# A change to a kernel

A Trainium2 kernel in raw Bass. Each change is traced through the code before it is run; then its result is given, and at the end why.

## The inputs

From the reference program:

~~~python
kernel_name = 'mk_lm_tower_d2_tok_ids256_r4_1a3ced'
~~~

The reference program's inputs, by name, type and shape:

~~~text
x: int32 [8, 512]
L0_tok_emb_byte: float32 [64, 64]
L0_tok_hash_tables: float32 [4, 1024, 64]
L0_tok_Wq: float32 [64, 64]
L0_tok_bq: float32 [64]
L0_tok_conv_w: float32 [64, 1, 4]
L0_tok_conv_b: float32 [64]
L0_tok_Win: float32 [132, 128]
L0_tok_b_in: float32 [128]
L0_tok_Wg: float32 [128, 32]
L0_tok_bg: float32 [32]
L0_tok_Wi: float32 [128, 32]
L0_tok_bi: float32 [32]
L0_tok_Wo: float32 [32, 128]
L0_tok_bo: float32 [128]
L0_tok_ln_g: float32 [128]
L0_tok_ln_b: float32 [128]
L0_tok_mlp_w: float32 [3, 128, 128]
L0_tok_mlp_b: float32 [3, 128]
L0_tok_Wout: float32 [128, 64]
L0_tok_bout: float32 [64]
L0_attn_Wq: float32 [64, 64]
L0_attn_bq: float32 [64]
L0_attn_Wk: float32 [64, 64]
L0_attn_bk: float32 [64]
L0_attn_Wv: float32 [64, 64]
L0_attn_bv: float32 [64]
L0_attn_Wo: float32 [64, 64]
L0_attn_bo: float32 [64]
L0_attn_shift_logits: float32 [4, 4]
L0_attn_alibi_slope: float32 [4]
L0_ffn_W1: float32 [64, 256]
L0_ffn_b1: float32 [256]
L0_ffn_Wg: float32 [256, 8]
L0_ffn_bg: float32 [8]
L0_ffn_Wd: float32 [8, 256, 64]
L0_ffn_bd: float32 [8, 64]
L1_attn_Wqkv: float32 [64, 1536]
L1_attn_bqkv: float32 [1536]
L1_attn_W0: float32 [512, 64]
L1_attn_b0: float32 [64]
L1_ffn_Wq_pk: float32 [64, 512]
L1_ffn_pk_keys: float32 [2, 64, 8, 32]
L1_ffn_Wq: float32 [64, 512]
L1_ffn_keys_table: float32 [32768, 64]
L1_ffn_values_table: float32 [32768, 64]
L1_ffn_Wo: float32 [512, 64]
~~~

## The kernel

This version passes the check below. Parts that the changes do not touch are left out, as marked.

~~~python
from contextlib import ExitStack
import concourse.bass as bass
from concourse import mybir
F32 = mybir.dt.float32
BF16 = mybir.dt.bfloat16
I32 = mybir.dt.int32
U32 = mybir.dt.uint32
ALU = mybir.AluOpType
ACT = mybir.ActivationFunctionType
AX = mybir.AxisListType
P = 128
D = 64
B, T = 8, 512
NTOK = B * T
TT = T // P
# ... lines 16 to 18 left out
        self.eng, self.sem, self.n = eng, sem, 0
    def did(self, ins):
        ins.then_inc(self.sem, 1)
        self.n += 1
        return self.n
    def wait(self, n=None):
        self.eng.wait_ge(self.sem, self.n if n is None else n)
# ... lines 26 to 32 left out
def bc(ap, axis, n):
    a = ap.unsqueeze(axis)
    shape = list(a.shape)
    shape[axis] = n
    return a.broadcast_to(shape)
# ... lines 38 to 44 left out
def ln_apply(dve, s, xn, x, moments, std):
    s.did(dve.reciprocal(std[:, :], std[:, :]))
    s.wait()
    for t in range(TT):
        ins = dve.tensor_scalar(xn[:, t, :], x[:, t, :], moments[:, t, 0:1], std[:, t:t + 1], ALU.subtract, ALU.mult)
# ... lines 50 to 81 left out
def tower_tok(nc, w, x, xpad, h_out):
    with ExitStack() as ctx:
        def sb(name, shape, dt=F32):
            return ctx.enter_context(nc.sbuf_tensor("tok_" + name, shape, dt))
# ... lines 86 to 88 left out
        def sem(name):
            sems.append(ctx.enter_context(nc.semaphore("tok_" + name)))
            return sems[-1]
# ... lines 92 to 116 left out
        ident = sb("ident", [P, P])
# ... lines 118 to 209 left out
        R = range(2)
# ... lines 211 to 246 left out
        S = {n: sem(n) for n in names.split()}
# ... lines 248 to 251 left out
        with nc.Block() as block:
            @block.sync
            def _(sp):
# ... lines 255 to 263 left out
                def store(p):
                    for b, q, k in of_pair(p):
                        sp.wait_ge(S["h_ready"], q + 1)
                        sp.dma_start(h_out[q * T:(q + 1) * T, :].rearrange("(t p) d -> p t d", p=P), h_tok[b][:, :, :]).then_inc(stored[b], 16)
# ... lines 268 to 287 left out
            def _(dve):
# ... lines 289 to 326 left out
                def convolution(p):
                    for b, q, k in of_pair(p):
# ... lines 329 to 332 left out
                        for n in range(1, KC):
                            s.wait()
                            ins = dve.scalar_tensor_tensor(conv[k][n % 2][:, :], featT[k][:, n:n + T], conv_w[:, n:n + 1], conv[k][(n + 1) % 2][:, :], ALU.mult, ALU.add)
# ... lines 336 to 540 left out
    return sum(adds_both(k) for k in range(g))
def shifted_attention(nc, w, h_in, h_out):
    with ExitStack() as ctx:
        def sb(name, shape, dt=F32):
            return ctx.enter_context(nc.sbuf_tensor("at0_" + name, shape, dt))
# ... lines 546 to 548 left out
        def sem(name):
            sems.append(ctx.enter_context(nc.semaphore("at0_" + name)))
            return sems[-1]
        R = range(2)
# ... lines 553 to 562 left out
        ident = sb("ident", [P, P])
# ... lines 564 to 600 left out
        S = {n: sem(n) for n in names.split()}
# ... lines 602 to 661 left out
        with nc.Block() as block:
# ... lines 663 to 843 left out
            def _(pe):
# ... lines 845 to 899 left out
                def values(g):
# ... lines 901 to 943 left out
def experts_and_projection(nc, w, w1_, h_in, h_out, qkvT):
    with ExitStack() as ctx:
        def sb(name, shape, dt=F32):
            return ctx.enter_context(nc.sbuf_tensor("exp_" + name, shape, dt))
# ... lines 948 to 950 left out
        def sem(name):
            sems.append(ctx.enter_context(nc.semaphore("exp_" + name)))
            return sems[-1]
        R = range(2)
# ... lines 955 to 966 left out
        ident = sb("ident", [P, P])
# ... lines 968 to 980 left out
        best = sb("best", [P, TT])
# ... lines 982 to 988 left out
        ps_r = [ps(f"ps_r{k}") for k in range(3)]
# ... lines 990 to 993 left out
        S = {n: sem(n) for n in names.split()}
# ... lines 995 to 1054 left out
        with nc.Block() as block:
# ... lines 1056 to 1206 left out
            def _(pe):
                for name, banks in (("T_used", 1), ("hid_ready", HC0), ("y_used", 2), ("rows_dve", 1), ("rows_act", 2)):
                    pe.sem_inc(S[name], banks)
# ... lines 1210 to 1215 left out
                def rows_of(k, f):
                    for c in range(3):
# ... lines 1218 to 1221 left out
                        pe.matmul(ps_r[c][:, :], wqkv[:, c, f, :], ynT[:, :], start=True, stop=True).then_inc(S["rows_ps"], 1)
# ... lines 1223 to 1254 left out
HEADS2, NKEYS, DKEY, TOPK = 8, 64, 32, 16
NKV = NKEYS * NKEYS
GROUPS = 2 * HEADS2
LOW = -3.0e38
MASKED = -1.0e30
RUNS, _a = [], 0
while _a < TOPK:
    _n = TOPK // (_a + 1)
    _e = _a
    while _e < TOPK and TOPK // (_e + 1) == _n:
        _e += 1
    RUNS.append((_a, _e, _n))
# ... lines 1267 to 1274 stand in the diff
NTILES = B * TT
ALL = NTILES * HEADS2
LAG = HEADS2 + 3
FIRST_STEP, LAST_STEP = -TT * HEADS2, ALL + LAG + 3
def steps():
    for g in range(FIRST_STEP, LAST_STEP):
        yield g, g // HEADS2, g % HEADS2
def front_bank():
    order = []
    for slot in range(-TT, NTILES):
        if 0 <= slot + 3 < NTILES:
            order += [("sim0", slot + 3), ("sim1", slot + 3), ("q", slot + 3)]
        if 0 <= slot + TT < NTILES:
            order.append(("xn", slot + TT))
    return {one: n for n, one in enumerate(order)}
def transposed_bank():
    order = []
    for g, slot, h in steps():
        w = g - LAG
        if h == 1 and 0 <= slot - 1 < NTILES:
            order.append(("keys", slot - 1))
        if 0 <= w - 1 < ALL:
            order.append(("prob", w - 1))
        if w >= 10 and w % HEADS2 == 2:
            order += [("out", w // HEADS2 - 1), ("y", w // HEADS2 - 1)]
# ... lines 1300 to 1306 stand in the diff
            return ctx.enter_context(nc.sbuf_tensor("sq_" + name, shape, dt))
        def ps(name):
            return ctx.enter_context(nc.psum_tensor("sq_" + name, [P, 512], F32))
        sems = []
        def sem(name):
            sems.append(ctx.enter_context(nc.semaphore("sq_" + name)))
            return sems[-1]
        R = range(2)
        ident = sb("ident", [P, P])
# ... lines 1316 to 1333 left out
        head_base = sb("head_base", [P, HEADS2])
        number = sb("number", [P, NKEYS])
        cand_id = number[:, 0:CANDS]
        code_of_rank = sb("code_of_rank", [P, TOPK])
        sim = [sb(f"sim{b}", [P, GROUPS, NKEYS]) for b in R]
        sim_rest = sb("sim_rest", [P, GROUPS, NKEYS])
        tops = sb("tops", [P, 2, 2, HEADS2, TOPK])
        top_at = sb("top_at", [P, GROUPS, TOPK], U32)
        cands = sb("cands", [P, 2, HEADS2, CANDS])
        cand_rest = sb("cand_rest", [P, HEADS2, CANDS])
        best = sb("best", [P, HEADS2, TOPK])
        best_at = sb("best_at", [P, HEADS2, TOPK], U32)
        best_at_f = sb("best_at_f", [P, HEADS2, TOPK])
        scratch = sb("scratch", [P, 2 * TOPK * CANDS])
# ... lines 1348 to 1367 stand in the diff
        future = sb("future", [P, P])
        wo = sb("wo", [P, PAIRS, D])
# ... lines 1370 to 1377 left out
        ps_z = ps("ps_z")
        ps_r = ps("ps_r")
# ... lines 1380 to 1383 left out
        ps_o = ps("ps_o")
        loaded, gp_made, dve_made, pe_made, zeroed = sem("loaded"), sem("gp_made"), sem("dve_made"), sem("pe_made"), sem("zeroed")
# ... lines 1386 to 1396 stand in the diff
            src = qkvT[:, :, q * T:(q + 1) * T].rearrange("f p t -> p f t")
            sp.dma_start(d_q[q % 2][:, :, :], src).then_inc(S["d_q_in"], 16)
            sp.dma_start(d_x[q % 2][:, :, :], h_in[q * T:(q + 1) * T, :].rearrange("(t p) d -> p t d", p=P)).then_inc(S["d_q_in"], 16)
        def load_kv(sp, n):
            for m, dst in ((1, d_k), (2, d_v)):
                src = qkvT[:, :, m * NTOK + n * P:m * NTOK + (n + 1) * P].rearrange("f p t -> p f t")
                sp.dma_start(dst[n % 2][:, :, :], src).then_inc(d_kv_in[n % 2], 16)
        with nc.Block() as block:
            @block.sync
            def _(sp):
                for dst, src in ((wpkT, "Wq_pkT"), (keysT, "keysT")):
                    sp.dma_start(dst[:, :, :], w2[src]).then_inc(loaded, 16)
# ... lines 1409 to 1412 left out
                sp.dma_start(wq[:, :], w2["Wq"]).then_inc(loaded, 16)
                sp.dma_start(wo[:, :, :], w2["Wo"].rearrange("(f p) o -> p f o", p=P)).then_inc(loaded, 16)
# ... lines 1415 to 1421 left out
            def _(pool):
                pool.iota(row[0][:, 0, 0:HEADS2], [[NKV, HEADS2]], base=0, channel_multiplier=0).then_inc(gp_made, 1)
                pool.iota(row[1][:, 0:4, :].rearrange("p a b -> p (a b)"), [[1, NKEYS]], base=0, channel_multiplier=0).then_inc(gp_made, 1)
                pool.memset(ident[:, :], 0.0).then_inc(gp_made, 1)
# ... lines 1426 to 1441 left out
            def _(dve):
                dve.memset(w0[:, :, :], 0.0).then_inc(zeroed, 1)
                dve.memset(eps[:, :], EPS)
                for half in R:
# ... lines 1446 to 1452 stand in the diff
                for half in R:
                    dve.wait_ge(pe_made, half + 1)
                    dve.tensor_copy(wsim[:, half * 512:(half + 1) * 512], ps_f[0:D, :]).then_inc(dve_made, 1)
        with nc.Block() as block:
            @block.sync
            def _(sp):
# ... lines 1459 to 1474 stand in the diff
                    sp.wait_ge(y_stored[t], 16 * B)
            @block.gpsimd
            def _(pool):
                for half in range(2):
                    pool.memset(rows[half][:, :, :], 0.0).then_inc(S["spread_made"], 1)
                    pool.wait_ge(S["spread_made"], 3 * half + 1)
                    pool.affine_select(out=rows[half][:, :, :].rearrange("p b (j i) -> p b j i", i=NKEYS), in_=rows[half][:, :, :].rearrange("p b (j i) -> p b j i", i=NKEYS),
                                       compare_op=ALU.not_equal, fill=1.0, base=-NBLOCKS * half,
                                       pattern=[[-2, NBLOCKS // 2], [-1, 2], [0, NKEYS]], channel_multiplier=1).then_inc(S["spread_made"], 1)
                    pool.wait_ge(S["spread_made"], 3 * half + 2)
                    pool.affine_select(out=rows[half][:, :, :].rearrange("p b (j i) -> p b j i", i=NKEYS), in_=rows[half][:, :, :].rearrange("p b (j i) -> p b j i", i=NKEYS),
                                       compare_op=ALU.not_equal, fill=1.0, base=-NKEYS,
# ... lines 1487 to 1506 stand in the diff
                pe.sem_inc(S["d_vals_used"], 1)
                pe.sem_inc(S["f_used"], 1)
                pe.sem_inc(S["c_scores"], 1)
                pe.sem_inc(S["c_probs"], 2)
                pe.sem_inc(S["t_used"], 1)
                pe.sem_inc(S["o_used"], 1)
                pe.sem_inc(S["mix_used"], 1)
                def diagonal_scores(d):
                    n, h = divmod(d, HEADS1)
                    f = slice((h % 2) * D, (h % 2 + 1) * D)
# ... lines 1517 to 1519 left out
                        pe.wait_ge(d_kv_in[n % 2], 32 * (n // 2 + 1))
                    pe.wait_ge(S["d_exp"], d + 1)
# ... lines 1522 to 1529 stand in the diff
                    mm.then_inc(S["t_ps"], 1)
                def causal_scores(w):
                    tile, h = divmod(w, HEADS2)
                    t = tile % TT
                    f = slice((h % 2) * D, (h % 2 + 1) * D)
# ... lines 1535 to 1541 left out
                    pe.matmul(ps_c[:, own], ident[:, :], future[:, :], start=False, stop=True).then_inc(S["c_scores"], 1)
# ... lines 1543 to 1568 left out
                def mix(u):
                    v = gather_unit(u)
                    pe.wait_ge(S["mix_used"], v + 1)
                    pe.wait_ge(S["d_vals_used"], min(NTILES, u // HEADS2 + TT) + 1)
                    pe.wait_ge(S["rows_weighted"], v + 1)
                    slot = rows[v % GSLOTS]
                    for k in range(TOPK // 4):
                        mm = pe.matmul(ps_v[:, :], ident[:, :], slot[:, 4 * k:4 * k + 4, :].rearrange("p k c -> p (k c)"), start=(k == 0), stop=(k == TOPK // 4 - 1))
                    mm.then_inc(S["mix_ps"], 1)
                def front(tile, part):
                    x = xnT[:, tile % TT, :]
                    pe.wait_ge(S["f_used"], F_AT["sim0", tile] + part + 1)
# ... lines 1581 to 1590 left out
                        mm = pe.matmul(ps_f[:, 2 * f:2 * f + 2], d_prod[:, f, :], head_sum[:, :], start=True, stop=True)
                    mm.then_inc(S["d_dots"], 1)
# ... lines 1593 to 1599 stand in the diff
                    pe.wait_ge(S["f_used"], F_AT["xn", n] + 1)
                    pe.wait_ge(S["xn_ready"], n + 1)
                    pe.transpose(ps_f[0:D, 0:P], xn[:, :], ident[:, :]).then_inc(S["f_ps"], 1)
# ... lines 1603 to 1652 stand in the diff
                        causal_projection(w // HEADS2 - 1)
                    if d + 1 < ALL:
# ... lines 1655 to 1664 stand in the diff
                    act.wait_ge(S["d_q_in"], 32 * (q + 1))
# ... lines 1666 to 1685 left out
                def front(tile, part):
                    first = F_AT["sim0", tile]
                    act.wait_ge(S["f_ps"], first + part + 1)
                    if part < 2:
# ... lines 1690 to 1693 left out
                        if part == 1:
                            act.wait_ge(S["f_used"], first + 3)
                            act.sem_inc(S["sim_ready"], 1)
                    else:
# ... lines 1698 to 1703 left out
                        act.sem_inc(S["q_ready"], 1)
# ... lines 1705 to 1712 left out
                def dense_exponentials(c):
                    act.wait_ge(S["z_ready"], c + 1)
                    if c:
                        act.wait_ge(S["dense_ps"], c)
                    act.activation(dense_w[:, :, :].rearrange("p a b -> p (a b)"), ps_z[:, :], ACT.Exp).then_inc(S["e_ready"], 1)
                def weigh(u):
# ... lines 1719 to 1722 left out
                    act.wait_ge(gathered[v % GSLOTS], 16 * TOPK * (v // GSLOTS + 1))
                    slot = rows[v % GSLOTS]
                    for k in range(TOPK):
                        ins = act.activation(slot[:, k, :], slot[:, k, :], ACT.Copy, scale=weight[tile % 3][:, h, k:k + 1])
                    ins.then_inc(S["rows_weighted"], 1)
                for f in range(PAIRS):
                    scale_queries(0, f)
                for g, slot, h in steps():
                    d, w = g + UN, g - LAG
                    n = slot + TT
                    if d % UN in (16, 18, 20, 22) and d // UN + 1 < B:
                        scale_queries(d // UN + 1, (d % UN - 16) // 2)
                    if d < ALL:
                        diagonal_exponentials(d)
                    if 0 <= w < ALL:
                        causal_exponentials(w)
                    if h == 1 and 0 <= slot - 1 < NTILES:
                        keys(slot - 1)
                    if 0 <= w - 1 < ALL:
                        causal_transposed(w - 1)
# ... lines 1743 to 1749 stand in the diff
                        act.activation(weight[tile % 3][:, :, :], weight[tile % 3][:, :, :], ACT.Exp).then_inc(S["weight_exp"], 1)
                    if h == 7 and n < NTILES:
                        diagonal_tile(n)
# ... lines 1753 to 1760 stand in the diff
                dve.sem_inc(S["sim_used"], 2)
                def diagonal_unit(d):
                    n, h = divmod(d, HEADS1)
                    k = d % UN
                    dve.wait_ge(S["d_scores"], d + 1)
                    dve.tensor_reduce(d_negmax[:, k:k + 1], ps_d[:, :], AX.X, ALU.max, negate=True).then_inc(S["d_bias"], 1)
# ... lines 1767 to 1771 left out
                    if h == HEADS1 - 1:
# ... lines 1773 to 1775 left out
                        dve.tensor_tensor(d_attn[:, units], ps_f[:, 0:HEADS1], d_negmax[:, units], ALU.add).then_inc(S["d_pre"], 1)
                def diagonal_tile(n):
# ... lines 1778 to 1786 left out
                    dve.wait_ge(S["d_vals"], n + 1)
                    dve.tensor_tensor(weighted[:, :, :], ps_v[:, :].rearrange("p (h o) -> p h o", o=D), bc(d_attn[:, units], 2, D), ALU.mult).then_inc(S["d_vals_used"], 1)
# ... lines 1789 to 1791 left out
                    dve.tensor_tensor(m, m, x, ALU.add).then_inc(S["mid_ready"], 1)
                    dve.wait_ge(S["mid_ready"], n + 1)
# ... lines 1794 to 1802 left out
                    dve.tensor_scalar(xn[:, :], m, moments[:, 0:1], std[:, 0:1], ALU.subtract, ALU.mult).then_inc(S["xn_ready"], 1)
                def best8(groups, values, at, source, rest):
                    for g in groups:
                        ins = dve.max(values(g)[:, 0:8], source[:, g, :])
                    s.did(ins)
                    s.wait()
                    for g in groups:
                        dve.match_replace(rest[:, g, :], values(g)[:, 0:8], source[:, g, :], LOW)
                        ins = dve.max_index(at[:, g, 0:8], values(g)[:, 0:8], source[:, g, :])
                    s.did(ins)
                def next8(groups, values, at, rest):
                    s.wait()
                    for g in groups:
                        ins = dve.max(values(g)[:, 8:16], rest[:, g, :])
                    s.did(ins)
                    s.wait()
                    for g in groups:
                        ins = dve.max_index(at[:, g, 8:16], values(g)[:, 8:16], rest[:, g, :])
# ... lines 1821 to 1825 left out
                def candidates():
# ... lines 1827 to 1830 left out
                    at = 0
                    for a0, a1, nb in RUNS:
                        na = a1 - a0
                        first = tops[:, 0, :, :, a0:a1].rearrange("p v h a -> p (v h) a")
                        second = tops[:, 1, :, :, 0:nb].rearrange("p v h b -> p (v h) b")
                        ins = dve.tensor_tensor(
                            cands[:, :, :, at:at + na * nb].rearrange("p v h (a b) -> p (v h) a b", b=nb),
                            bc(first, 3, nb), bc(second, 2, na), ALU.add)
                        at += na * nb
# ... lines 1840 to 1898 stand in the diff
                        dve.tensor_copy(to, ps).then_inc(S["dense_used"], 1)
                    else:
                        dve.wait_ge(S["dense_used"], c)
                        dve.tensor_tensor(to, to, ps, ALU.add).then_inc(S["dense_used"], 1)
# ... lines 1903 to 1909 stand in the diff
                        dve.wait_ge(S["sim_ready"], tile + 1)
                    if piece < 4:
                        best8(range(4 * piece, 4 * piece + 4), top, top_at, sim[tile % 2], sim_rest)
                    elif piece in (4, 5):
                        next8(range(8 * (piece - 4), 8 * (piece - 3)), top, top_at, sim_rest)
                    elif piece == 6:
                        candidates()
                    elif piece in (7, 8):
                        best8(range(4 * (piece - 7), 4 * (piece - 6)), best_of, best_at, cands[:, 0], cand_rest)
                    elif piece == 9:
                        next8(range(HEADS2), best_of, best_at, cand_rest)
# ... lines 1921 to 1942 stand in the diff
                        s.did(dve.reciprocal(wsum[:, :], wsum[:, :]))
                        s.wait()
                        dve.tensor_tensor(weight[b][:, :, :], weight[b][:, :, :], bc(wsum[:, :], 2, TOPK), ALU.mult).then_inc(S["weight_ready"], 1)
                def store_mix(u):
                    tile, h = divmod(u, HEADS2)
                    dve.wait_ge(S["mix_ps"], gather_unit(u) + 1)
                    dve.tensor_reduce(kv[tile // TT % 2][:, tile % TT, :, h, :], ps_v[:, :].rearrange("p (k m c) -> p m c k", k=4, m=2), AX.X, ALU.add).then_inc(S["mix_used"], 1)
                def causal_max(w):
                    k = w % UN
                    dve.wait_ge(S["c_scores"], w + 2)
                    dve.tensor_reduce(c_negmax[:, k:k + 1], ps_c[:, 0:(k // HEADS2 + 1) * P], AX.X, ALU.max, negate=True).then_inc(S["c_max"], 1)
                def causal_normalise(tile):
# ... lines 1955 to 1958 left out
                    dve.tensor_tensor(out[tile % 2][:, :, :], ps_o[:, :].rearrange("p (h c) -> p h c", c=D), bc(c_inv[:, units], 2, D), ALU.mult).then_inc(S["o_used"], 1)
                def causal_tile(tile):
# ... lines 1961 to 1963 left out
                    dve.tensor_tensor(y[:, tile % TT, :], ps_t[:, 0:D], mid[:, tile % (2 * TT), :], ALU.add).then_inc(S["t_used"], 1)
# ... lines 1965 to 1990 stand in the diff
                        causal_tile(w // HEADS2 - 1)
                    if h == 7 and n < NTILES:
# ... lines 1993 to 1995 left out
LAID = (["x"] + ["L0_tok_" + n for n in (
    "emb_byteT hash_rows Wq bq conv_w conv_b Win b_in Wg bg Wi bi WoT bo ln_g ln_b mlp_w mlp_bT Wout bout").split()]
# ... lines 1998 to 2004 stand in the diff
    xpad = nc.dram_tensor("chars_padded", (B, WMAX + T), I32, kind="Internal").ap()
# ... lines 2006 to 2013 left out
def kernel(**inputs):
# ... lines 2015 to 2022 left out
    t["L0_tok_hash_rows"] = laid["L0_tok_hash_tables"].reshape(NW * HASH_MOD, E_TOK)
    for n in "qkvo":
        t[f"L0_attn_W{n}T"] = laid[f"L0_attn_W{n}"].T
    t["L1_attn_Wqkv_heads"] = laid["L1_attn_Wqkv"].reshape(D, 3, D, HEADS1).transpose(0, 1, 3, 2).reshape(D, -1)
    t["L1_attn_bqkv_heads"] = laid["L1_attn_bqkv"].reshape(3, D, HEADS1).transpose(0, 2, 1).reshape(-1)
    t["L1_attn_W0_heads"] = laid["L1_attn_W0"].reshape(D, HEADS1, D).transpose(1, 0, 2)
# ... lines 2029 to 2036 stand in the diff
        arrays["in_" + name] = v
# ... lines 2038 to 2041 left out
    return r["out_0"].reshape(B, T, D)
~~~

## The check

Each version is built for the chip and then run in the instruction-level simulator with its race detector on. The run must end, and the outputs must be finite and agree with the reference within bounds. A version can fail by a data race, a semaphore race, a deadlock, NaN or inf, wrong values, a read of memory that it has not written, or a refusal by the build. The simulator fills memory that was never written with NaN and refuses most reads of bytes that still belong to an earlier tile. The race detector takes semaphore waits and drains, with what follows from them, as order. Queue order serves between TensorE's matmuls and transposes, except in the row-tile case below; on another engine it does not order a compute instruction's write after an earlier compute instruction's read, whatever the distance. It also counts as data races, when nothing orders them, two engines on one PSUM bank and 32-partition quadrant, reads included; two matmuls from different row tiles of one tiling mode into one bank and quadrant; and two Pool instructions in which different Q7 cores both read or both write the same 16 partitions, the cores being counted from each operand's start partition. A wait on an engine's compute instruction covers its earlier compute instructions. Most reads of SBUF or PSUM bytes last written under another tensor's name are refused, padding included.

## Change 1, to the kernel above

~~~diff
--- before.py
+++ after.py
@@ -1267,8 +1267,12 @@
     _a = _e
 CANDS = sum((e - a) * n for a, e, n in RUNS)
 KV = 2 * D
-GSLOTS = 4
-DENSE = HEADS2 - 1
+GSLOTS = 5
+DENSE = (3, 7)
+ND = len(DENSE)
+GATHERED = [h for h in range(HEADS2) if h not in DENSE]
+NG = len(GATHERED)
+CHUNKS = 6
 NBLOCKS = NKV // P
 PER_STEP = NBLOCKS // HEADS2
 UN = TT * HEADS2
@@ -1300,7 +1304,7 @@
     return {one: n for n, one in enumerate(order)}
 F_AT, T_AT = front_bank(), transposed_bank()
 def gather_unit(u):
-    return u // HEADS2 * DENSE + u % HEADS2
+    return u // HEADS2 * NG + sum(h < u % HEADS2 for h in GATHERED)
 def sequence_pipeline(nc, w1, w2, qkvT, h_in, h_out):
     with ExitStack() as ctx:
         def sb(name, shape, dt=F32):
@@ -1348,20 +1352,20 @@
         is_cand = [scratch[:, k * TOPK * CANDS:(k + 1) * TOPK * CANDS].rearrange("p (k c) -> p k c", c=CANDS) for k in R]
         is_key = scratch[:, 0:TOPK * NKEYS].rearrange("p (k c) -> p k c", c=NKEYS)
         weighted = scratch[:, 0:HEADS1 * D].rearrange("p (h o) -> p h o", o=D)
-        split_rest = scratch[:, 0:P]
+        split_rest = scratch[:, 0:ND * P].rearrange("p (n t) -> p n t", t=P)
         row_f = sb("row_f", [P, HEADS2, TOPK])
         row = [sb(f"row{b}", [P, HEADS2, TOPK], I32) for b in range(3)]
         weight = [sb(f"weight{b}", [P, HEADS2, TOPK]) for b in range(3)]
         wsum = sb("wsum", [P, HEADS2])
         rows = [sb(f"rows{k}", [P, TOPK, KV]) for k in range(GSLOTS)]
         wpkT, keysT = rows[2][0:DKEY, :, 0:D], rows[3][0:DKEY, :, 0:NKEYS]
-        row_count = sb("row_count", [P, TOPK])
-        dense_rest = sb("dense_rest", [P, CANDS])
-        second_at = sb("second_at", [P, TOPK])
-        stack = [sb(f"stack{k}", [P, 2, 2, NKEYS]) for k in R]
-        stackT = sb("stackT", [P, 4, P], BF16)
+        row_count = sb("row_count", [P, ND, TOPK])
+        dense_rest = sb("dense_rest", [P, ND, CANDS])
+        kept_at = sb("kept_at", [P, ND, 2, TOPK])
+        stack = [sb(f"stack{k}", [P, ND, 2, 2, NKEYS]) for k in R]
+        stackT = sb("stackT", [P, ND, 4, P], BF16)
         spread = sb("spread", [P, NBLOCKS, P], BF16)
-        dense_table = sb("dense_table", [P, NBLOCKS, KV])
+        chunk = [sb(f"chunk{k}", [P, PER_STEP, KV]) for k in range(CHUNKS)]
         dense_w = sb("dense_w", [P, PER_STEP, P])
         qT = [sb(f"qT{b}", [P, PAIRS, T]) for b in R]
         kv = [sb(f"kv{b}", [P, TT, 2, HEADS2, D]) for b in R]
@@ -1386,11 +1390,12 @@
         names = ("d_q_in d_q_scaled d_scores d_bias d_exp d_prod_ready d_dots d_pre d_attn d_vals d_vals_used mid_ready "
                  "moments_ready std_ready xn_ready f_ps f_used sim_ready sim_used best_centred weight_exp row_ready "
                  "mix_used weight_ready rows_weighted mix_ps q_ready c_scores c_max c_probs t_ps t_used c_vals o_used "
-                 "table_in spread_made spread_kept stack_ready stack_ps stackT_ready z_ready e_ready dense_w_ready dense_ps dense_used "
+                 "spread_made spread_kept stack_ready stack_ps stackT_ready z_ready e_ready dense_w_ready dense_ps dense_used "
                  "dense_kv")
         S = {n: sem(n) for n in names.split()}
         y_stored = [sem(f"y_stored{t}") for t in range(TT)]
         d_kv_in = [sem(f"d_kv_in{k}") for k in R]
+        chunk_in = [sem(f"chunk_in{k}") for k in range(CHUNKS)]
         dve_steps = sem("dve_steps")
         gathered = [nc.alloc_semaphore(f"sq_gathered{k}") for k in range(GSLOTS)]
         def load_q(sp, q):
@@ -1446,7 +1451,8 @@
                     for column in R:
                         dve.memset(head_sum[half * D:(half + 1) * D, column:column + 1], float(half == column))
                 dve.wait_ge(gp_made, 4)
-                dve.tensor_copy(head_base[:, :], row[0][:, 0, 0:HEADS2])
+                for v, h in enumerate(GATHERED):
+                    dve.tensor_copy(head_base[:, v:v + 1], row[0][:, 0, h:h + 1])
                 dve.tensor_copy(number[:, :], row[1][:, 0:4, :].rearrange("p a b -> p (a b)")).then_inc(gp_made, 1)
                 dve.wait_ge(gp_made, 7)
                 dve.tensor_scalar(code_of_rank[:, :], number[:, 0:TOPK], -1.0, float(TOPK), ALU.mult, ALU.add)
@@ -1459,16 +1465,27 @@
                 def store(tile):
                     sp.wait_ge(S["t_used"], T_AT["y", tile] + 2)
                     sp.dma_start(h_out[tile * P:(tile + 1) * P, :], y[:, tile % TT, :]).then_inc(y_stored[tile % TT], 16)
-                sp.dma_start(dense_table[:, :, :], w2["table"][DENSE * NKV:(DENSE + 1) * NKV, :].rearrange("(b p) c -> p b c", p=P)).then_inc(S["table_in"], 16)
-                for n in range(NTILES):
-                    if n >= TT + 2:
-                        store(n - TT - 2)
-                    if n + 2 < NTILES:
-                        sp.wait_ge(S["d_vals"], n + 1)
-                        load_kv(sp, n + 2)
-                    if n % TT == 0 and n + TT < NTILES:
-                        sp.wait_ge(S["mid_ready"], n + 1)
-                        load_q(sp, n // TT + 1)
+                def load_chunk(c):
+                    if c >= CHUNKS:
+                        sp.wait_ge(S["dense_ps"], c - CHUNKS + 1)
+                    sp.dma_start(chunk[c % CHUNKS][:, :, :], w2["dense_rows"][c % ND, c // ND % HEADS2]).then_inc(chunk_in[c % CHUNKS], 16)
+                for c in range(2 * ND):
+                    load_chunk(c)
+                for g in range(FIRST_STEP, ALL):
+                    slot, h = divmod(g, HEADS2)
+                    n = slot + TT
+                    if g >= 0:
+                        for c in range(ND * (g + 2), min(ND * (g + 3), ND * ALL)):
+                            load_chunk(c)
+                    if h == 7 and n < NTILES:
+                        if n >= TT + 2:
+                            store(n - TT - 2)
+                        if n + 2 < NTILES:
+                            sp.wait_ge(S["d_vals"], n + 1)
+                            load_kv(sp, n + 2)
+                        if n % TT == 0 and n + TT < NTILES:
+                            sp.wait_ge(S["mid_ready"], n + 1)
+                            load_q(sp, n // TT + 1)
                 for tile in range(NTILES - TT - 2, NTILES):
                     store(tile)
                 for t in range(TT):
@@ -1487,20 +1504,20 @@
                                        pattern=[[0, NBLOCKS // 2], [0, 2], [-1, NKEYS]], channel_multiplier=1).then_inc(S["spread_made"], 1)
                 for u in range(ALL):
                     tile, h = divmod(u, HEADS2)
-                    if h == DENSE:
+                    if h in DENSE:
                         continue
                     v = gather_unit(u)
                     if u == 0:
                         pool.wait_ge(S["spread_kept"], 2)
-                    if tile == 0 and h % 2 == 0:
-                        pool.wait_ge(S["row_ready"], h // 2 + 1)
+                    if tile == 0 and v % 2 == 0:
+                        pool.wait_ge(S["row_ready"], v // 2 + 1)
                     elif h == 0:
-                        pool.wait_ge(S["row_ready"], tile + 4)
+                        pool.wait_ge(S["row_ready"], tile + (NG + 1) // 2)
                     if v >= GSLOTS:
                         pool.wait_ge(S["mix_ps"], v + 1 - GSLOTS)
                     for k in range(TOPK):
                         pool.indirect_dma_start(rows[v % GSLOTS][:, k, :], None, w2["table"],
-                                                bass.IndirectOffsetOnAxis(row[tile % 3][:, h, k:k + 1], 0)).then_inc(gathered[v % GSLOTS], 16)
+                                                bass.IndirectOffsetOnAxis(row[tile % 3][:, v % NG, k:k + 1], 0)).then_inc(gathered[v % GSLOTS], 16)
             @block.tensor
             def _(pe):
                 pe.sem_inc(S["d_exp"], 1)
@@ -1522,8 +1539,8 @@
                     pe.matmul(ps_d[:, :], d_k[n % 2][f, h // 2, :], d_q[n // TT % 2][f, h // 2, :],
                               start=True, stop=True).then_inc(S["d_scores"], 1)
                 def keys(tile):
-                    pe.wait_ge(S["mix_used"], DENSE * (tile + 1) + 1)
-                    pe.wait_ge(S["dense_kv"], tile + 1)
+                    pe.wait_ge(S["mix_used"], NG * (tile + 1) + 1)
+                    pe.wait_ge(S["dense_kv"], ND * (tile + 1))
                     pe.wait_ge(S["t_used"], T_AT["keys", tile] + 1)
                     for f in range(PAIRS):
                         mm = pe.transpose(ps_t[:, f * P:(f + 1) * P], kv[tile // TT % 2][:, tile % TT, 0, 2 * f:2 * f + 2, :].rearrange("p h c -> p (h c)"), ident[:, :])
@@ -1593,7 +1610,7 @@
                 def diagonal_values(n):
                     pe.wait_ge(S["d_vals_used"], n + 1)
                     if n >= TT:
-                        pe.wait_ge(S["mix_used"], DENSE * (n - TT + 1) + 1)
+                        pe.wait_ge(S["mix_used"], NG * (n - TT + 1) + 1)
                     for f in range(PAIRS):
                         mm = pe.matmul(ps_v[:, f * P:(f + 1) * P], d_v[n % 2][:, f, :], w0[:, f, :], start=True, stop=True)
                     mm.then_inc(S["d_vals"], 1)
@@ -1603,50 +1620,57 @@
                 def dense_transposes(tile):
                     pe.wait_ge(S["stack_ready"], tile + 1)
                     if tile:
-                        pe.wait_ge(S["dense_w_ready"], HEADS2 * tile)
-                    for k in R:
-                        mm = pe.transpose(ps_r[:, k * P:(k + 1) * P], stack[tile % 2][:, k, :, :].rearrange("p a b -> p (a b)"), ident[:, :])
+                        pe.wait_ge(S["dense_w_ready"], ND * HEADS2 * tile)
+                    for k in range(2 * ND):
+                        mm = pe.transpose(ps_r[:, k * P:(k + 1) * P], stack[tile % 2][:, k // 2, k % 2, :, :].rearrange("p a b -> p (a b)"), ident[:, :])
                     mm.then_inc(S["stack_ps"], 1)
                 def dense_spread(c):
+                    g, i = divmod(c, ND)
                     if c == 0:
                         pe.wait_ge(S["spread_kept"], 2)
-                    if c % HEADS2 == 0:
-                        pe.wait_ge(S["stackT_ready"], c // HEADS2 + 1)
+                    if g % HEADS2 == 0 and i == 0:
+                        pe.wait_ge(S["stackT_ready"], g // HEADS2 + 1)
                     if c:
                         pe.wait_ge(S["dense_used"], c)
                         pe.wait_ge(S["dense_w_ready"], c)
                     for k in range(PER_STEP):
-                        onto = spread[:, c % HEADS2 * PER_STEP + k, :]
+                        onto = spread[:, g % HEADS2 * PER_STEP + k, :]
                         cols = slice(k * P, (k + 1) * P)
                         for j in range(3):
-                            pe.matmul(ps_z[:, cols], onto, stackT[:, j, :], start=(j == 0), stop=(j == 2))
-                        mm = pe.matmul(ps_r[:, cols], onto, stackT[:, 3, :], start=True, stop=True)
+                            pe.matmul(ps_z[:, cols], onto, stackT[:, i, j, :], start=(j == 0), stop=(j == 2))
+                        mm = pe.matmul(ps_r[:, cols], onto, stackT[:, i, 3, :], start=True, stop=True)
                     mm.then_inc(S["z_ready"], 1)
                 def dense_values(c):
                     pe.wait_ge(S["dense_w_ready"], c + 1)
-                    if c == 0:
-                        pe.wait_ge(S["table_in"], 16)
+                    pe.wait_ge(chunk_in[c % CHUNKS], 16 * (c // CHUNKS + 1))
                     for k in range(PER_STEP):
-                        mm = pe.matmul(ps_z[:, 0:KV], dense_w[:, k, :], dense_table[:, c % HEADS2 * PER_STEP + k, :], start=(k == 0), stop=(k == PER_STEP - 1))
+                        mm = pe.matmul(ps_z[:, 0:KV], dense_w[:, k, :], chunk[c % CHUNKS][:, k, :], start=(k == 0), stop=(k == PER_STEP - 1))
                     mm.then_inc(S["dense_ps"], 1)
                 diagonal_scores(0)
                 for g, slot, h in steps():
                     d, w = g + UN, g - LAG
                     n = slot + TT
-                    if h == 1 and 0 <= slot - 1 < NTILES:
+                    if 0 <= g - 1 < ALL:
+                        dense_values(ND * g - 1)
+                    if h == 0 and 0 <= slot < NTILES:
+                        dense_transposes(slot)
+                    if h == 2 and 0 <= slot - 1 < NTILES:
                         keys(slot - 1)
                     if 0 <= w - 1 < ALL:
                         causal_transposes(w - 1)
                     if 0 <= w - 2 < ALL:
                         causal_values(w - 2)
+                    if 0 <= g < ALL:
+                        dense_spread(ND * g)
                     if 2 <= h <= 4 and 0 <= slot + 3 < NTILES:
                         front(slot + 3, h - 2)
                     if h == 6 and n < NTILES:
                         diagonal_dots(n)
+                    if 0 <= g - 1 < ALL and (g - 1) % HEADS2 not in DENSE:
+                        mix(g - 1)
                     if 0 <= g < ALL:
-                        dense_spread(g)
-                    if 0 <= g - 1 < ALL and (g - 1) % HEADS2 != DENSE:
-                        mix(g - 1)
+                        dense_values(ND * g)
+                        dense_spread(ND * g + 1)
                     if h == 7 and n < NTILES:
                         diagonal_values(n)
                     if w >= 10 and w % HEADS2 == 2:
@@ -1655,10 +1679,6 @@
                         diagonal_scores(d + 1)
                     if 0 <= w + 1 < ALL:
                         causal_scores(w + 1)
-                    if 0 <= g < ALL:
-                        dense_values(g)
-                    if h == 7 and 0 <= slot + 1 < NTILES:
-                        dense_transposes(slot + 1)
             @block.scalar
             def _(act):
                 def scale_queries(q, f):
@@ -1743,7 +1763,7 @@
                     if 2 <= h <= 4 and 0 <= slot + 3 < NTILES:
                         front(slot + 3, h - 2)
                     if 0 <= g < ALL:
-                        dense_exponentials(g)
+                        dense_exponentials(ND * g)
                     if h == 6 and 0 <= slot + 2 < NTILES:
                         tile = slot + 2
                         act.wait_ge(S["best_centred"], tile + 1)
@@ -1753,8 +1773,10 @@
                     if w >= 10 and w % HEADS2 == 2:
                         act.wait_ge(S["t_ps"], T_AT["out", w // HEADS2 - 1] + 1)
                         act.activation(outT[:, :, :], ps_t[:, :].rearrange("p (f t) -> p f t", t=P), ACT.Copy).then_inc(S["t_used"], 1)
-                    if 0 <= g < ALL and h != DENSE:
+                    if 0 <= g < ALL and h not in DENSE:
                         weigh(g)
+                    if 0 <= g < ALL:
+                        dense_exponentials(ND * g + 1)
             @block.vector
             def _(dve):
                 s = Steps(dve, dve_steps)
@@ -1840,59 +1862,67 @@
                     s.did(ins)
                     s.wait()
                 def table_rows(heads):
-                    for h in heads:
-                        eq = is_cand[h % 2][:, :, :]
+                    for v in heads:
+                        h = GATHERED[v]
+                        eq = is_cand[v % 2][:, :, :]
                         s.did(dve.tensor_tensor(eq, bc(cand_id[:, :], 1, TOPK), bc(best_at_f[:, h, :], 2, CANDS), ALU.is_equal))
                         s.wait()
                         s.did(dve.tensor_tensor(eq, eq, bc(cands[:, 1, h, :], 1, TOPK), ALU.mult))
                         s.wait()
-                        s.did(dve.tensor_reduce(row_f[:, h, :], eq, AX.X, ALU.add))
+                        s.did(dve.tensor_reduce(row_f[:, v, :], eq, AX.X, ALU.add))
                 def dense_counts():
-                    s.did(dve.match_replace(dense_rest[:, :], best[:, DENSE, 8:16], cand_rest[:, DENSE, :], LOW))
-                    s.wait()
-                    s.did(dve.tensor_scalar(dense_rest[:, :], dense_rest[:, :], LOW, None, ALU.is_equal))
+                    for i, h in enumerate(DENSE):
+                        ins = dve.match_replace(dense_rest[:, i, :], best[:, h, 8:16], cand_rest[:, h, :], LOW)
+                    s.did(ins)
+                    s.wait()
+                    s.did(dve.tensor_scalar(dense_rest[:, :, :], dense_rest[:, :, :], LOW, None, ALU.is_equal))
                     s.wait()
                     at = 0
                     for a0, a1, nb in RUNS:
                         na = a1 - a0
-                        ins = dve.tensor_reduce(row_count[:, a0:a1], dense_rest[:, at:at + na * nb].rearrange("p (a b) -> p a b", b=nb), AX.X, ALU.add)
+                        ins = dve.tensor_reduce(row_count[:, :, a0:a1], dense_rest[:, :, at:at + na * nb].rearrange("p i (a b) -> p i a b", b=nb), AX.X, ALU.add)
                         at += na * nb
                     s.did(ins)
-                def chosen_keys(to, at, values):
-                    s.did(dve.tensor_tensor(is_key, bc(number[:, :], 1, TOPK), bc(at, 2, NKEYS), ALU.is_equal))
-                    s.wait()
-                    s.did(dve.tensor_tensor(is_key, is_key, bc(values, 2, NKEYS), ALU.mult))
-                    s.wait()
-                    s.did(dve.tensor_reduce(to, is_key.rearrange("p k c -> p c k"), AX.X, ALU.add))
-                def dense_ranks(tile):
-                    s.did(dve.tensor_copy(second_at[:, :], top_at[:, HEADS2 + DENSE, :]))
-                    s.wait()
-                    chosen_keys(stack[tile % 2][:, 1, 0, :], second_at[:, :], code_of_rank[:, :])
-                def dense_stack(tile):
-                    chosen_keys(stack[tile % 2][:, 1, 1, :], tops[:, 0, 1, DENSE, :], row_count[:, :])
-                    s.did(dve.tensor_copy(stack[tile % 2][:, 0, 0, :], sim[tile % 2][:, HEADS2 + DENSE, :]))
-                    s.did(dve.tensor_scalar(stack[tile % 2][:, 0, 1, :], sim[tile % 2][:, DENSE, :], best[:, DENSE, 0:1], None, ALU.subtract))
+                def dense_scores(tile):
+                    for i, h in enumerate(DENSE):
+                        dve.tensor_copy(kept_at[:, i, 0, :], tops[:, 0, 1, h, :])
+                        dve.tensor_copy(kept_at[:, i, 1, :], top_at[:, HEADS2 + h, :])
+                        dve.tensor_copy(stack[tile % 2][:, i, 0, 0, :], sim[tile % 2][:, HEADS2 + h, :])
+                        ins = dve.tensor_scalar(stack[tile % 2][:, i, 0, 1, :], sim[tile % 2][:, h, :], best[:, h, 0:1], None, ALU.subtract)
+                    s.did(ins)
                     s.wait()
                     dve.sem_inc(S["sim_used"], 1)
-                    dve.sem_inc(S["stack_ready"], 1)
+                def dense_codes(tile, part):
+                    i, second = divmod(part, 2)
+                    s.wait()
+                    s.did(dve.tensor_tensor(is_key, bc(number[:, :], 1, TOPK), bc(kept_at[:, i, second, :], 2, NKEYS), ALU.is_equal))
+                    s.wait()
+                    s.did(dve.tensor_tensor(is_key, is_key, bc(code_of_rank[:, :] if second else row_count[:, i, :], 2, NKEYS), ALU.mult))
+                    s.wait()
+                    s.did(dve.tensor_reduce(stack[tile % 2][:, i, 1, 1 - second, :], is_key.rearrange("p k c -> p c k"), AX.X, ALU.add))
+                    if part == 2 * ND - 1:
+                        s.wait()
+                        dve.sem_inc(S["stack_ready"], 1)
                 def dense_split(tile):
                     dve.wait_ge(S["stack_ps"], tile + 1)
-                    dve.wait_ge(S["z_ready"], HEADS2 * tile)
-                    s.did(dve.tensor_copy(stackT[:, 3, :], ps_r[:, P:2 * P]))
-                    s.did(dve.tensor_copy(stackT[:, 0, :], ps_r[:, 0:P]))
-                    s.wait()
-                    s.did(dve.tensor_tensor(split_rest, ps_r[:, 0:P], stackT[:, 0, :], ALU.subtract))
-                    s.wait()
-                    s.did(dve.tensor_copy(stackT[:, 1, :], split_rest))
-                    s.wait()
-                    dve.tensor_tensor(stackT[:, 2, :], split_rest, stackT[:, 1, :], ALU.subtract).then_inc(S["stackT_ready"], 1)
+                    dve.wait_ge(S["z_ready"], ND * HEADS2 * tile)
+                    both = ps_r[:, :].rearrange("p (n k t) -> p n k t", n=ND, k=2)
+                    s.did(dve.tensor_copy(stackT[:, :, 3, :], both[:, :, 1, :]))
+                    s.did(dve.tensor_copy(stackT[:, :, 0, :], both[:, :, 0, :]))
+                    s.wait()
+                    s.did(dve.tensor_tensor(split_rest, both[:, :, 0, :], stackT[:, :, 0, :], ALU.subtract))
+                    s.wait()
+                    s.did(dve.tensor_copy(stackT[:, :, 1, :], split_rest))
+                    s.wait()
+                    dve.tensor_tensor(stackT[:, :, 2, :], split_rest, stackT[:, :, 1, :], ALU.subtract).then_inc(S["stackT_ready"], 1)
                 def dense_weights(c):
                     dve.wait_ge(S["e_ready"], c + 1)
                     e = dense_w[:, :, :].rearrange("p a b -> p (a b)")
                     dve.scalar_tensor_tensor(e, ps_r[:, :], float(TOPK) + 0.5, e, ALU.is_gt, ALU.mult).then_inc(S["dense_w_ready"], 1)
                 def dense_sum(c):
-                    tile, part = divmod(c, HEADS2)
-                    to = kv[tile // TT % 2][:, tile % TT, :, DENSE, :]
+                    tile, part = divmod(c // ND, HEADS2)
+                    h = DENSE[c % ND]
+                    to = kv[tile // TT % 2][:, tile % TT, :, h, :]
                     ps = ps_z[:, 0:KV].rearrange("p (m c) -> p m c", m=2)
                     dve.wait_ge(S["dense_ps"], c + 1)
                     if part == 0:
@@ -1903,7 +1933,7 @@
                     if part == HEADS2 - 1:
                         dve.wait_ge(S["dense_used"], c + 1)
                         dve.wait_ge(S["weight_ready"], tile + 1)
-                        dve.tensor_scalar(to, to, weight[tile % 3][:, DENSE, 0:1], None, ALU.mult).then_inc(S["dense_kv"], 1)
+                        dve.tensor_scalar(to, to, weight[tile % 3][:, h, 0:1], None, ALU.mult).then_inc(S["dense_kv"], 1)
                 def choose(tile, piece):
                     b = tile % 3
                     if piece == 0:
@@ -1921,22 +1951,20 @@
                         dve.tensor_tensor(weight[b][:, :, :], best[:, :, :], best[:, :, 0:1].broadcast_to([P, HEADS2, TOPK]), ALU.subtract).then_inc(S["best_centred"], 1)
                         s.wait()
                         s.did(dve.tensor_copy(best_at_f[:, :, :], best_at[:, :, :]))
-                    elif piece in (10, 11, 12, 13):
-                        s.wait()
-                        heads = slice(2 * (piece - 10), min(DENSE, 2 * (piece - 9)))
+                    elif piece in (10, 11, 12):
+                        s.wait()
+                        heads = slice(2 * (piece - 10), min(NG, 2 * (piece - 9)))
                         table_rows(range(heads.start, heads.stop))
                         if tile == 0:
                             s.wait()
                             dve.tensor_tensor(row[b][:, heads, :], row_f[:, heads, :], bc(head_base[:, heads], 2, TOPK), ALU.add).then_inc(S["row_ready"], 1)
-                        if piece == 10:
+                        if piece == 12:
                             dense_counts()
-                        if piece == 13:
-                            dense_ranks(tile)
+                            dense_scores(tile)
                     elif piece == 14:
                         s.wait()
                         if tile:
-                            dve.tensor_tensor(row[b][:, 0:DENSE, :], row_f[:, 0:DENSE, :], bc(head_base[:, 0:DENSE], 2, TOPK), ALU.add).then_inc(S["row_ready"], 1)
-                        dense_stack(tile)
+                            dve.tensor_tensor(row[b][:, 0:NG, :], row_f[:, 0:NG, :], bc(head_base[:, 0:NG], 2, TOPK), ALU.add).then_inc(S["row_ready"], 1)
                         dve.wait_ge(S["weight_exp"], tile + 1)
                         s.did(dve.tensor_reduce(wsum[:, :], weight[b][:, :, :], AX.X, ALU.add))
                         s.wait()
@@ -1965,26 +1993,32 @@
                 for g, slot, h in steps():
                     d, w = g + UN, g - LAG
                     n, chosen = slot + TT, slot + 2
+                    if 0 <= g - 1 < ALL:
+                        dense_weights(ND * g - 1)
                     if d < ALL:
                         diagonal_unit(d)
+                    if 0 <= w < ALL:
+                        causal_max(w)
                     if slot == -2 and h < 2:
                         dve.wait_ge(S["spread_made"], 3 * h + 3)
                         dve.tensor_copy(spread[:, h * NBLOCKS // 2:(h + 1) * NBLOCKS // 2, :], rows[h][:, :, :]).then_inc(S["spread_kept"], 1)
+                    if 0 <= g - 1 < ALL:
+                        dense_sum(ND * g - 1)
+                    if h == 0 and 0 <= slot < NTILES:
+                        s.wait()
+                        dense_split(slot)
                     if 0 <= chosen < NTILES:
                         choose(chosen, 2 * h)
-                    if 0 <= g - 1 < ALL:
-                        dense_sum(g - 1)
-                    if h == 0 and 0 <= slot < NTILES:
-                        s.wait()
-                        dense_split(slot)
-                    if 0 <= w < ALL:
-                        causal_max(w)
-                    if 0 <= chosen < NTILES and 2 * h + 1 < 14:
-                        choose(chosen, 2 * h + 1)
-                    if 0 <= g - 1 < ALL and (g - 1) % HEADS2 != DENSE:
+                    if 0 <= g < ALL:
+                        dense_weights(ND * g)
+                    if 0 <= g - 1 < ALL and (g - 1) % HEADS2 not in DENSE:
                         store_mix(g - 1)
                     if 0 <= g < ALL:
-                        dense_weights(g)
+                        dense_sum(ND * g)
+                    if 0 <= chosen < NTILES and 2 * h + 1 < 13:
+                        choose(chosen, 2 * h + 1)
+                    if 1 <= h <= 2 * ND and 0 <= slot + 1 < NTILES:
+                        dense_codes(slot + 1, h - 1)
                     if w >= 9 and w % HEADS2 == 1:
                         causal_normalise(w // HEADS2 - 1)
                     if w >= 10 and w % HEADS2 == 2:
@@ -1998,7 +2032,7 @@
         + ["L0_attn_" + n for n in "WqT bq WkT bk WvT bv WoT bo shift_logits alibi_slope".split()]
         + ["L0_ffn_" + n for n in "W1 b1 Wg bg Wd bd".split()]
         + ["L1_attn_" + n for n in "Wqkv_heads bqkv_heads W0_heads b0".split()]
-        + ["L1_ffn_" + n for n in "Wq_pkT keysT Wq table Wo".split()])
+        + ["L1_ffn_" + n for n in "Wq_pkT keysT Wq table dense_rows Wo".split()])
 def build(nc, a, out):
     outs = [nc.dram_tensor(f"h{n}", (NTOK, D), F32, kind="Internal").ap() for n in range(3)] + [out]
     tok = {k[7:]: v for k, v in a.items() if k.startswith("L0_tok_")}
@@ -2029,8 +2063,9 @@
     t["L1_ffn_Wq_pkT"] = laid["L1_ffn_Wq_pk"].reshape(D, GROUPS, DKEY).transpose(2, 1, 0)
     t["L1_ffn_keysT"] = laid["L1_ffn_pk_keys"].transpose(3, 0, 2, 1).reshape(DKEY, GROUPS, NKEYS)
     t["L1_ffn_table"] = np.concatenate([laid["L1_ffn_keys_table"], laid["L1_ffn_values_table"]], axis=1)
+    t["L1_ffn_dense_rows"] = t["L1_ffn_table"].reshape(HEADS2, HEADS2, PER_STEP, P, KV)[list(DENSE)].transpose(0, 1, 3, 2, 4)
     laid.update(t)
-    nc = bacc.Bacc("TRN2", target_bir_lowering=False, num_devices=1)
+    nc = bacc.Bacc("TRN2", target_bir_lowering=False, num_devices=1, dynamic_dma_scratch_size=8192)
     arrays, aps = {}, {}
     for name in LAID:
         v = np.ascontiguousarray(laid[name])
~~~

### Trace

1. The hunks, in order.
- Constants: GSLOTS 4 to 5, DENSE becomes (3, 7), with ND=2, GATHERED, NG=6 and CHUNKS=6.
- `gather_unit` renumbers the gathered units.
- Buffers: `split_rest`, `row_count`, `dense_rest`, `kept_at`, `stack` and `stackT` gain an ND axis; `dense_table` becomes six `chunk` tiles; `rows` has five.
- Semaphores: `table_in` goes, `chunk_in[6]` comes.
- `head_base`: six column copies.
- Sync: the loop over tiles becomes a loop over g, with `load_chunk`.
- Pool: `h in DENSE`, new `row_ready` numbers, index column `v % NG`.
- PE: counts in `keys` and `diagonal_values`; four transposes; two spreads and two value products per step; `keys` moves from h==1 to h==2; `dense_transposes` moves to h==0.
- ACT: two `dense_exponentials` per step.
- DVE: two-head counts, scores, codes, split, weights and sums, in a new order.
- Host: `dense_rows` input and `dynamic_dma_scratch_size=8192`.

2. Space. CANDS = 16+8+5+4+3+2+2+2+8 = 50.
- Growth per partition: one `rows` 8192, chunks 6·4·128·4 = 12288, `stack` 2048, `stackT` 1024, `row_count` 64, `dense_rest` 200, `kept_at` 256−64 = 192. The sum is 24008.
- Removed: `dense_table` 32·128·4 = 16384. Net tensor growth is 7624 bytes.
- The Trainium skill gives 16 KiB per partition as DMA-descriptor scratch. If the new argument halves it, 8192 bytes return and the net is −568. The full total cannot be formed. Whether the smaller ring holds every gather is not settled by the printed lines.

3. Gather numbering. Heads 0,1,2,4,5,6 give v = 0..5; unit 8 gives v=6; unit 254 (tile 31, h=6) gives 31·6+5 = 191. Pool reads `row[..][:, v % NG, k]`, and DVE writes `row_f[:, v, :]` with `h = GATHERED[v]`. For tile 0, pieces 10, 11 and 12 make three `row_ready` increments; v=0,2,4 wait for 1,2,3. Tile 1 waits for 1+(7//2) = 4, and piece 14 of tile 1 makes the fourth. v=2 is h=2 and v=4 is h=5, so both columns are in their slices. The numbering agrees.

4. Chunks. `load_chunk(c)` for c≥6 waits `dense_ps` c−5, which is `dense_values(c-6)` done, the last reader of that slot. c=0..3 load first; g=0 loads 4 and 5; g=1 loads 6 and 7, waiting 1 and 2; the last is c=511. `dense_values(c)` waits `16 * (c // CHUNKS + 1)` on the slot's own semaphore. A second DMA on one slot cannot be in flight with the first, because PE consumed the first. Host shape [2, 8, P, 4, KV] from reshape (8,8,4,128,128)[[3,7]] transposed (0,1,3,2,4) matches `[c % ND, c // ND % HEADS2]`.

5. Dense banks. Could `ps_z` be overwritten early? `dense_spread(c)` waits `dense_used` c and `dense_w_ready` c. For c=1: `dense_sum(0)` in DVE step 0 supplies the first, `dense_weights(0)` the second. For c=16, DVE step 8 performs `dense_weights(15)`, then `dense_sum(15)`, then the split of tile 1; PE step 8 performs `dense_values(15)`, then the transposes. `dense_transposes(1)` waits `dense_w_ready` 16, which `dense_weights(15)` brings. The split waits `z_ready` 16, reached by `dense_spread(15)`. The order closes, and no circular wait appears inside the dense chain itself.

6. `stack`. `dense_codes(slot+1, 0..3)` runs at h=1..4 and `stack_ready` rises at part 3. `dense_scores(slot+2)` runs at h=6, writing `kept_at` and the other parity of `stack` after all codes of tile slot+1. PE transposes `stack` of tile slot+1 at the next h=0. `row_count` is rewritten at h=6, after the codes at h≤4. This closes.

7. `keys` on PE now runs at `h == 2`. What does the rest of the kernel expect? `transposed_bank` is unchanged and appends `("keys", slot - 1)` at `h == 1`, ahead of `("prob", w - 1)`. ACT is unchanged too: `if h == 1 and 0 <= slot - 1 < NTILES: keys(slot - 1)`, placed before `causal_transposed(w - 1)` and before `dense_exponentials(ND * g)`. So bank `ps_t` is numbered and drained for h==1, while PE fills it one step later.

8. Trip g=9 (slot 1, h 1).
- ACT reaches `keys(0)`. T_AT["keys",0] is 0, and nothing uses the bank earlier, since the first prob needs g−12 ≥ 0. The body of ACT `keys` is among the left-out lines. It must consume what PE transposes into `ps_t`, and the printed counterpart for `out` waits `t_ps` for T_AT+1. With that same form ACT waits for `t_ps` ≥ 1.
- The only first source of `t_ps` is PE `keys(0)`, now at g=10.
- PE at g=9: `dense_values(17)` needs `dense_w_ready` 18. It comes from `e_ready` 18, made by `dense_exponentials(17)` in ACT step 8, so it passes. `dense_spread(18)` passes after `dense_sum(17)`. Next `dense_values(18)` waits `dense_w_ready` 19.
- DVE `dense_weights(18)` waits `e_ready` 19.
- `e_ready` 19 comes from ACT `dense_exponentials(18)`, in step 9 after `keys(0)`.

ACT waits for PE step 10, PE waits for DVE, and DVE waits for ACT. The Trainium skill's architecture page says each engine runs its own instruction stream and meets the others only through semaphores, so nothing lets PE step over its wait to step 10. The cycle is closed.

9. Does a later trip depend less on the hidden body? At g=17, w−1 = 5. The order has keys(1) before prob(5), but PE issues `causal_transposes(5)` at g=17 and `keys(1)` at g=18. If `causal_transposes` waits `t_used` by T_AT in the way `keys` does, it needs T_AT["keys",1]+2, while only T_AT["keys",1]+1 has been reached. That is a second stall. If neither hidden body waited, ACT would touch `ps_t` unordered with PE, a race instead. The numbered tables and the printed waits on `t_ps` and `t_used` show the waiting form is in use.

10. Remaining places. `dense_kv` makes two increments per tile, at parts 7 of both heads, and `keys` waits 2·(tile+1); for tile 0 that is `dense_sum(14)` in step 7 and `dense_sum(15)` in step 8, so it would be met by g=10. `mix_used` waits 6·(tile+1)+1, with initial 1; this agrees. Sync's last y stores are unaffected in number.

11. Weighing. The scratch size is a possible fault only. The `keys` step mismatch occurs at g=9 on every schedule, because the dense exponentials follow `keys` on ACT and PE's second half of the step needs them. The forecast is a hang in the sequence pipeline at its first `keys`, with the hidden ACT body the one uncertainty.

Verdict before the run: it deadlocks (chance of passing: 4 in 100).

### Result

The version deadlocked.

~~~text
DeadlockException: Deadlock detected!
simulate(): machine quiescent with 8 timeline(s) still parked — deadlock:
  Core 0: PE waits for DVE, DVE waits for ACT, ACT waits for PE.
  The program has branches, so an instruction said to be still to come may never run.
  Core 0: PE is stuck at I-21071 (EventSemaphore, just before kernel.py:1647): sq_dense_w_ready (Sem248) is 18 and must be >= 19. DVE I-47552 (TensorScalarPtr, kernel.py:1921) would add 1, but DVE is stuck at it; 493 more instructions would add to it.
  Core 0: DVE is stuck at I-47552 (TensorScalarPtr, kernel.py:1921): sq_e_ready (Sem247) is 18 and must be >= 19. ACT I-39378 (Activation, kernel.py:1737) would add 1, but comes 2 instructions after I-39375, where ACT is stuck; 493 more instructions would add to it.
  Core 0: ACT is stuck at I-39375 (Activation, kernel.py:1694): sq_t_ps (Sem237) is 0 and must be >= 1. PE I-21108 (Matmult, kernel.py:1546) would add 1, but comes 32 instructions after I-21071, where PE is stuck; 351 more instructions would add to it.
  Core 0: SP is stuck at I-9759 (DMACopy, kernel.py:1471): sq_dense_ps (Sem249) is 18 and must be >= 19. PE I-21075 (Matmult, kernel.py:1647) would add 1, but comes 4 instructions after I-21071, where PE is stuck; 493 more instructions would add to it.
  Core 0: PL is stuck at I-11503 (RegisterMove, just before kernel.py:1519): sq_mix_ps (Sem232) is 7 and must be >= 8. PE I-21135 (Matmult, kernel.py:1593) would add 1, but comes 55 instructions after I-21071, 
~~~

## Trying a fix

Steps 7 and 8 found this fault: `sq_t_ps` 0 of 1 is ACT's, `sq_e_ready` 18 of 19 DVE's, `sq_dense_w_ready` 18 of 19 PE's. PE's `keys` must return to `h == 1`, matching unchanged `transposed_bank` and ACT; moving those would alter three places. The PL line is cut.

~~~diff
--- before.py
+++ after.py
@@ -1655,5 +1655,5 @@
                     if h == 0 and 0 <= slot < NTILES:
                         dense_transposes(slot)
-                    if h == 2 and 0 <= slot - 1 < NTILES:
+                    if h == 1 and 0 <= slot - 1 < NTILES:
                         keys(slot - 1)
                     if 0 <= w - 1 < ALL:
~~~

At g=9 PE now issues `keys(0)` before `dense_values(18)`. Its `dense_kv` count of 2 comes from `dense_sum(14)` and `dense_sum(15)`, both in DVE steps before 9, and `mix_used` 7 comes from step 7. So ACT can reach `dense_exponentials(18)`. The order in `ps_t` again follows `transposed_bank`, also at g=17. The patch adds no bytes or counts. Later races or the smaller DMA scratch may still show, but the dense chain closes in every printed step. Chance of passing: 89 in 100.

The patched version passed the check.

The run confirms that `h == 1` on PE cures the deadlock and that the smaller DMA scratch passes in the simulator; the patched version was not run on a chip. It gives up the change's one-step delay of PE's `keys`. The text before the patch says "would alter three places". With PE kept at `h == 2`, the printed code shows only two places left to alter: `transposed_bank` and ACT's call. The bodies that use the bank are partly left out.

## Why change 1 failed

The rule is that PE and ACT must take the turns of `ps_t` in the order that `transposed_bank` numbers, and that no engine may wait for a turn that its partner can reach only after that engine's own later work. A difference of one step is harmless where neither is broken. In the passing kernel all three used `h == 1`. Change 1 left ACT's `keys(0)` in step 9, ahead of the exponentials that PE needs before it reaches its own `keys(0)` in step 10. A chip would hang too (not run): these are real semaphore waits, and the Trainium skill's page on debugging hangs names unsatisfiable semaphore waits as a cause.

The trace in hindsight. The forecast of a deadlock was right, and step 8 decided it. Steps 7 to 9 relied on left-out bodies of ACT `keys` and `causal_transposes`. The message confirms the ACT wait on `sq_t_ps`, while the second stall of step 9, at g=17, was never reached and stays not run. In the patched version PE issues `keys(1)` before `causal_transposes(5)` again, as the table numbers them. The open doubt of step 2, whether 8192 bytes of scratch suffice, is settled for the simulator only, since the patch leaves that argument alone and the version passes. The closures of steps 3 to 6 and 10 agree with that pass.

To carry over. When a change moves one engine's use of a shared PSUM bank to another pipeline step, check that the engine at the other end and any table that numbers the bank's turns still give one order, then walk the waits between the two engines' places for a cycle.
